# A change to a kernel

A Trainium2 kernel in raw Bass. Each change is traced through the code before it is run; then its result is given, and at the end why.

## The inputs

From the reference program:

~~~python
kernel_name = 'mk_adj_preln_d4_adj_r2_2b8be6'
~~~

The reference program's inputs, by name, type and shape:

~~~text
x: float32 [4096, 128]
adj: float32 [4096, 4096]
L0_gnn_gat_W: float32 [3, 128, 128]
L0_gnn_gat_a: float32 [3, 256, 1]
L0_gnn_edge_Wih: float32 [384, 128]
L0_gnn_edge_Whh: float32 [384, 128]
L0_gnn_edge_bih: float32 [384]
L0_gnn_edge_bhh: float32 [384]
L0_gnn_node_Wih: float32 [384, 128]
L0_gnn_node_Whh: float32 [384, 128]
L0_gnn_node_bih: float32 [384]
L0_gnn_node_bhh: float32 [384]
L1_gnn_weight: float32 [128, 128]
L1_gnn_bias: float32 [128]
L2_gnn_W: float32 [128, 128]
L2_gnn_attn_src: float32 [1, 128]
L2_gnn_attn_dst: float32 [1, 128]
L3_gnn_evals: float32 [4096]
L3_gnn_t: float32 [1]
~~~

## The kernel

This version passes the check below. Parts that the changes do not touch are left out, as marked.

~~~python
from contextlib import ExitStack, nullcontext
import concourse.bass as bass
from concourse import mybir
F32 = mybir.dt.float32
BF16 = mybir.dt.bfloat16
I32 = mybir.dt.int32
ALU = mybir.AluOpType
ACT = mybir.ActivationFunctionType
AX = mybir.AxisListType
P = 128
N = 4096
C = 128
T = N // P
CH = 512
Q = N // CH
B = CH // P
G = T // B
# ... lines 18 to 24 stand in the diff
STEEP = 2.0 ** 126
NEAR_UNIT = 2.0 ** -64
TINY = 1e-15
# ... lines 28 to 34 stand in the diff
    def __init__(self, engine, sem):
        self.engine, self.sem, self.at, self.n = engine, sem, 0, 0
    def __call__(self, instruction):
        self.n += 1
        instruction.then_inc(self.sem, 1)
        self.engine.wait_ge(self.sem, self.at + self.n)
    def also(self, instruction):
        self.n += 1
        instruction.then_inc(self.sem, 1)
    def enter(self, i, per):
        self.kept, self.per = self.at + self.n, per
        self.at, self.n = i * per + self.kept, 0
    def leave(self, times):
        assert self.n == self.per, (self.n, self.per)
        self.at, self.n = self.kept + times * self.per, 0
class Count:
    def __init__(self):
        self.at, self.n = 0, 0
    def __call__(self):
        self.n += 1
        return self.at + self.n
    def enter(self, i, per):
        self.kept, self.per = self.at + self.n, per
        self.at, self.n = i * per + self.kept, 0
    def leave(self, times):
        assert self.n == self.per, (self.n, self.per)
        self.at, self.n = self.kept + times * self.per, 0
def s_flat(s, i):
    return s[:, 3 * i:3 * i + 3, :].rearrange("p a t -> p (a t)")
def build(nc, x, adj, adjT, diag, gatW, gatWT, gata, wih, whh, bih, bhh, w1, bias1, w2, att_s, att_d,
          evals, t_in, ident_in, notI_in, sel_in, out):
    PASS_SUPPORT, PASS_MAX, PASS_HEADS, PASS_HYP, PASS_GATMAX, PASS_GAT, PASS_SPEC, PASS_BACK = range(8)
    ctx = ExitStack()
    with ctx:
        def sb(name, shape, dt=F32):
            return ctx.enter_context(nc.sbuf_tensor(name, shape, dt))
        def sem(name):
            return ctx.enter_context(nc.semaphore(name))
        banks = [ctx.enter_context(nc.psum_tensor(f"bank{i}", [P, CH], F32)) for i in range(8)]
        arena = sb("arena", [P, 188 * 256])
        def at(kb, *dims, dt=F32):
            n = 1
            for d in dims:
                n *= d
            words = n if dt == F32 else n // 2
            start = int(kb * 256)
            v = arena[:, start:start + words]
            if dt != F32:
                v = v.bitcast(dt)
            if len(dims) == 1:
                return v
            names = "abcd"[:len(dims)]
            return v.rearrange(f"p ({' '.join(names)}) -> p {' '.join(names)}", **dict(zip(names, dims)))
# ... lines 88 to 90 left out
        X = at(64, T, C)
        R = 80
        H = at(R, T, C)
        HT = at(R + 16, N)
# ... lines 95 to 100 left out
        gwT = at(R + 88, HEADS * C)
        V, VR = at(R + 90, T, 2 * HEADS), at(R + 91, T, 2 * HEADS)
        V19 = at(R + 92, T, VC, dt=BF16)
        gw = at(R + 104, HEADS * C)
# ... lines 105 to 111 left out
        nm_c = [at(R + 16 + 6 * i, HEADS, CH) for i in range(2)]
        att_c = at(R + 28, CH)
# ... lines 114 to 119 stand in the diff
        chunk = at(R + 80, CH)
        src_bc = at(R + 16, N)
        M2 = at(R, T, C)
        acc4, tmp4, h4 = (at(R + 48 + 2 * i, B, C) for i in range(3))
# ... lines 124 to 126 left out
        dst_all = [at(R + 48, N), at(R + 32, N)]
# ... lines 128 to 130 left out
        ident = sb("ident", [P, P])
        not_i = sb("not_i", [P, 15 * P], BF16)
        sel = sb("sel", [P, 8])
        wx = [sb(f"wih{i}", [P, 3 * C]) for i in range(2)]
        wh = [sb(f"whh{i}", [P, 3 * C]) for i in range(2)]
        ga = sb("ga", [P, 2 * HEADS])
        U = sb("U", [P, 2 * HEADS])
        bi = sb("bi", [P, 2, 3])
        bh = sb("bh", [P, 2, 3])
        bsum = sb("bsum", [P, 2, 3])
        w1s = sb("w1s", [P, C])
        w2s = sb("w2s", [P, C])
        avec = sb("avec", [P, 4, C])
        dg = sb("dg", [P, T])
# ... lines 145 to 154 left out
        bn, mv = sb("bn", [P, B, 6]), sb("mv", [P, B, 2])
        ln = sb("ln", [P, 4, B])
        ones = sb("ones", [P, 1])
        sup_d = nc.dram_tensor("sup_d", (P, N), F32, kind="Internal").ap()
        attT_d = nc.dram_tensor("attT_d", (P, CH + N), F32, kind="Internal").ap()
        hT_d = nc.dram_tensor("hT_d", (P, N), F32, kind="Internal").ap()
# ... lines 161 to 167 stand in the diff
            heads_ready exponents_ready att_copied gates_done gate_r gate_z gate_n_in gate_n gru_out
            gru_turned x_updated mx_done mx_copied norms_ready norms_rooted tanh_in tanh_out log_in log_out
# ... lines 170 to 173 left out
                       den_summed sums_cleared pool_settled pe_settled act_settled dve_settled""".split()
# ... lines 175 to 181 stand in the diff
        out_v = out.rearrange("(t p) c -> p t c", p=P)
# ... lines 183 to 188 left out
        def _(sp):
            def load(p, i, g, src):
                sp.wait_ge(freed[g], i + (8 * p + 1))
                dst = ring[g] if p in (PASS_MAX, PASS_GATMAX) else groups[g]
# ... lines 193 to 198 stand in the diff
                if p in (PASS_MAX, PASS_GATMAX):
                    for half in range(2):
# ... lines 201 to 211 left out
        def _(pool):
            pool.memset(ones[:], 1.0).then_inc(S["ones_ready"], 1)
# ... lines 214 to 221 stand in the diff
                loads += [(wx[i][:], wih[i]), (wh[i][:], whh[i]), (bi[:, i, :], bih[i]), (bh[:, i, :], bhh[i])]
            assert len(loads) == N_LOADS
            for dst, src in loads:
                pool.dma_start(dst, src).then_inc(S["const_loaded"], 16)
            pool.wait_ge(S["turn_copied"], G)
            pool.dma_start(hT_d, HT).then_inc(S["hT_stored"], 16)
            with pool.Fori(0, Q) as q:
                pool.wait_ge(S["support_copied"], 3 * q + 1)
                settle(pool, "pool_settled")
                pool.dma_start(sup_d[:, bass.ds(q * CH, CH)], sup_c).then_inc(S["support_stored"], 16)
            pool.wait_ge(S["edges_scaled"], 2)
# ... lines 233 to 235 left out
            pool.wait_ge(S["flag_ready"], 1)
# ... lines 237 to 245 stand in the diff
                        settle(pool, "pool_settled")
                        d = ring_all[:, bass.ds(i * (G * P) + (g * SLOT + g * P), P)]
                        pool.tensor_tensor(d, d, not_i[:, 7 * P:8 * P], ALU.mult).then_inc(S["blocks_cleared"], 1)
# ... lines 249 to 285 left out
            pool.dma_start(attT_d[:, Q * CH:], att_c).then_inc(S["att_stored"], 16)
# ... lines 287 to 296 stand in the diff
            pool.dma_start(src_bc, gat_d[0:T, :].rearrange("t p -> (t p)").partition_broadcast(P))\
                .then_inc(S["src_broadcast"], 16)
            pool.wait_ge(S["gat_rows_ready"], 2)
# ... lines 300 to 307 stand in the diff
                    if g > 1:
# ... lines 309 to 317 left out
            with pool.Fori(0, Q) as q:
                pool.wait_ge(S["ready_to_store"], q + 1)
                settle(pool, "pool_settled")
                pool.dma_start(out_v[:, bass.ds(q * B, B), :], X[:, bass.ds(q * B, B), :]).then_inc(S["out_stored"], 16)
# ... lines 322 to 328 stand in the diff
                for k in range(G):
                    pe.wait_ge(S["h_ready"], G * l + k + 1)
                    if turned[0] >= 2:
                        pe.wait_ge(S["turn_copied"], turned[0] - 1)
                    for b in range(B):
                        last = pe.transpose(banks[turned[0] % 2][:, b * P:(b + 1) * P], H[:, B * k + b, :], ident[:])
                    last.then_inc(S["tiles_turned"], 1)
# ... lines 336 to 366 left out
            for h in range(HEADS):
                last = pe.matmul(banks[4][:, 2 * h:2 * h + 2], gwT[:, h * C:(h + 1) * C], ga[:, 2 * h:2 * h + 2],
# ... lines 369 to 371 left out
            def edge_values(k):
                pe.wait_ge(S["turn_copied"], k + 1)
                for t in range(B * k, B * k + B):
                    last = pe.matmul(banks[5][:, 6 * t:6 * t + 6], HT[:, t * P:(t + 1) * P], U[:], start=True, stop=True)
                last.then_inc(S["v_ready"], 1)
            for k in turn(0):
                if k:
# ... lines 379 to 384 stand in the diff
                    for b in range(B):
                        t = B * g + b
                        first, end = t == 0, t == T - 1
                        pe.matmul(banks[2][:], H[:, t, :], groups[g][:, b, :], start=first, stop=end)
                        pe.matmul(banks[3][0:VC, :], V19[:, t, :], mask_pos[g % 2][:, b, :], start=first, stop=end)
                        last = pe.matmul(banks[4][NEG0:NEG0 + VC, :], V19[:, t, :], mask_neg[g % 2][:, b, :],
# ... lines 391 to 421 left out
            with pe.Fori(0, Q // 2) as qq:
                for i in range(2):
                    q = qq * 2 + i
                    pe.wait_ge(S["att_copied"], q + 1)
                    for k in range(G * HEADS):
# ... lines 427 to 431 left out
                        for b in range(B):
                            last = pe.matmul(banks[i][:], hW[:, B * g + b, h * C:(h + 1) * C], probs[k % 4][:, b, :],
                                             start=(k == 0 and b == 0), stop=(k == G * HEADS - 1 and b == B - 1))
                        last.then_inc(S["probs_free"], 1)
            def gates(q, cell):
# ... lines 437 to 444 stand in the diff
                    pe.matmul(bank[gate][:], wx[cell][:, gate * C:(gate + 1) * C], xin, start=True, stop=False)
                    pe.matmul(bank[gate][:], wh[cell][:, gate * C:(gate + 1) * C], HT[:, chunk_q], start=False, stop=True)
# ... lines 447 to 463 stand in the diff
                    project(k - 1, w1s[:])
            project(G - 1, w1s[:])
            def turn_normalised(q):
                pe.wait_ge(S["h_ready"], q + (2 * G + 1))
                for b in range(B):
                    last = pe.transpose(banks[5][:, b * P:(b + 1) * P], h4[:, b, :], ident[:])
                last.then_inc(S["tiles_turned"], 1)
            def project_chunk(q):
                pe.wait_ge(S["turn_copied"], q + (2 * G + 1))
                for b in range(B):
                    last = pe.matmul(banks[6][:, b * P:(b + 1) * P], hT4[:, b * P:(b + 1) * P], w2s[:], start=True, stop=True)
# ... lines 475 to 533 left out
        def _(act):
            def root(l, q):
                act.wait_ge(S["ln_var"], q + (G * l + 1))
                act.activation(ln[:, 1, :], ln[:, 0, :], ACT.Sqrt).then_inc(S["ln_sd"], 1)
            def turn_copy(l, k):
                act.wait_ge(S["tiles_turned"], G * l + k + 1)
                act.activation(HT[:, k * CH:(k + 1) * CH], banks[(G * l + k) % 2][:], ACT.Copy)\
                    .then_inc(S["turn_copied"], 1)
            def evacuate(q, p, u):
# ... lines 543 to 553 stand in the diff
            act.activation(V.rearrange("p t v -> p (t v)"), banks[5][:, 0:6 * T], ACT.Copy).then_inc(S["v_copied"], 1)
            act.wait_ge(S["sums_cleared"], 1)
            with act.Fori(0, Q) as q:
                act.wait_ge(freed[G - 1], q + 2)
                act.activation(sup_c, banks[2][:], ACT.Copy).then_inc(S["support_copied"], 1)
                act.activation(sums[0:VC, bass.ds(q * CH, CH)], banks[3][0:VC, :], ACT.Copy).then_inc(S["support_copied"], 1)
# ... lines 560 to 575 left out
            for part in range(4):
                with act.Fori(0, 2) as i:
                    for g in range(G):
# ... lines 579 to 585 left out
                        for h in range(HEADS):
# ... lines 587 to 589 left out
                            act.activation(logits[k % 3], logits[k % 3], ACT.Exp, bias=nmx[:, k:k + 1], scale=-1.0,
                                           accum_out=col).then_inc(S["logits_used"], 1)
            act.wait_ge(S["row_max_final"], 1)
            act.activation(s_flat(s, 0), s_flat(s, 0), ACT.Exp).then_inc(S["den_scaled"], 1)
            act.activation(s_flat(s, 1), s_flat(s, 1), ACT.Exp).then_inc(S["den_scaled"], 1)
            act.wait_ge(S["den_ready"], 1)
# ... lines 596 to 601 stand in the diff
            with act.Fori(0, Q // 2) as qq:
                for i in range(2):
                    q = qq * 2 + i
                    for k in range(G * HEADS):
                        act.wait_ge(S["exponents_ready"], q * (G * HEADS * B) + B * (k + 1))
                        flat = probs[k % 4].rearrange("p b i -> p (b i)")
# ... lines 608 to 613 left out
                        if k == 16:
                            with act.If(qq) if i == 0 else nullcontext():
                                act.wait_ge(S["att_stored"], q * 16)
# ... lines 617 to 622 stand in the diff
                    act.wait_ge(S["gates_done"], n + 1)
                    if q:
# ... lines 625 to 644 stand in the diff
            row_tanh(s, 8, 8)
# ... lines 646 to 658 left out
                act.wait_ge(S["tiles_turned"], q + (2 * G + 1))
# ... lines 660 to 669 left out
            for half in range(2):
                with act.Fori(0, 4) as i:
                    for g in range(G):
                        act.wait_ge(loaded[g], i * 16 + 16 * (8 * PASS_GATMAX + 4 * half + 1))
                        act.wait_ge(S["signs_used"], i * G + (4 * G * half + g + 1))
# ... lines 675 to 677 left out
                        act.wait_ge(S["signs_ready"], i * G + (4 * G * half + g + 1))
                        act.sem_inc(freed[g], 1)
            act.wait_ge(S["gat_cols_turned"], 3)
            act.wait_ge(S["gat_rows_stored"], 16)
            act.activation(rows[0:2 * T, :], banks[2][0:2 * T, 0:P], ACT.Copy).then_inc(S["gat_rows_ready"], 1)
            act.wait_ge(S["dst_loaded"], 32)
            def slopes(q, g, first):
                if g >= 4 or not first:
                    act.wait_ge(S["gat_w_free"], q * G + (g - 3))
                    act.wait_ge(S["gat_summed"], q * (G - 1) + (max(g - 4, 1) if g >= 4 else g - 3))
                    settle(act, "act_settled")
                for b in range(B):
                    act.activation(gat_p[g % 4][:, b, :], dst_all[1][:, bass.ds(q * CH, CH)], ACT.Identity, scale=1.0,
                                   bias=s[:, 8, B * g + b:B * g + b + 1]).then_inc(S["gat_slope_ready"], 1)
# ... lines 692 to 697 left out
            def store_chunk(q):
# ... lines 699 to 702 left out
                act.activation(s[:, 6, :][:, bass.ds(q * B, B)], banks[4][:, 0:B], ACT.Copy).then_inc(S["acc_used"], 1)
            def attention(q, first, more):
                for g in range(G):
# ... lines 706 to 711 stand in the diff
                    act.activation(flat, flat, ACT.Exp).then_inc(S["gat_exp_ready"], 1)
                    if not first:
                        if g == 2:
                            copy_chunk(q - 1)
                        if g == 3:
                            copy_denominators(q - 1)
                        if g == 6:
                            store_chunk(q - 1)
# ... lines 720 to 725 left out
            copy_denominators(Q - 1)
# ... lines 727 to 734 stand in the diff
            act.wait_ge(S["exp_out"], Q + 1)
            with act.Fori(0, Q) as q:
                evacuate(q, PASS_SPEC, 2)
                for b in range(B):
                    last = act.activation(M1[:, bass.ds(q * B + b, 1), :].rearrange("p b c -> p (b c)"),
                                          banks[1][:, b * C:(b + 1) * C], ACT.Copy,
                                          scale=s[:, 7, :][:, bass.ds(q * B + b, 1)])
# ... lines 742 to 747 left out
        def _(dve):
# ... lines 749 to 751 left out
            def wide(col):
                return col.unsqueeze(2).broadcast_to([P, T, C])
            def sc(i):
                return s[:, i, :]
            def ts(o, a, s1, s2, op0, op1=ALU.bypass):
                ch(v.tensor_scalar(o, a, s1, s2, op0, op1) if s2 is not None else v.tensor_scalar(o, a, s1, None, op0))
            def tt(o, a, b_, op):
                ch(v.tensor_tensor(o, a, b_, op))
            def x_tile(q, b):
                return X[:, bass.ds(q * B + b, 1), :].rearrange("p b c -> p (b c)")
            def variances(l, q):
                settle(dve, "dve_settled")
                for b in range(B):
                    (ch if b == B - 1 else ch.also)(v.bn_stats(bn[:, b, :], x_tile(q, b)))
                settle(dve, "dve_settled")
# ... lines 767 to 780 stand in the diff
                v.tensor_scalar(h_of, h_of, 0.0, None, ALU.max).then_inc(S["h_ready"], 1)
                dve.wait_ge(S["h_ready"], q + (G * l + 1))
            for q in range(Q):
                if q % 2 == 0:
# ... lines 785 to 795 stand in the diff
                dst = V19[:, :, 1 + 6 * part:7 + 6 * part]
# ... lines 797 to 799 left out
                else:
                    v.tensor_copy(dst, src).then_inc(S["v19_ready"], 1)
            def clear_diagonal(q, g):
                diag_ap = diagonal_blocks(g)
                m = not_i[:, bass.ds(q * P + (7 - g) * P, P)].unsqueeze(1).broadcast_to([P, B, P])
                ch(v.tensor_tensor(diag_ap, diag_ap, m, ALU.mult))
# ... lines 806 to 811 stand in the diff
                    dve.wait_ge(loaded[g], q * 16 + 16)
# ... lines 813 to 817 left out
                    v.tensor_scalar(mask_pos[g % 2], groups[g], 0.0, None, ALU.is_gt).then_inc(S["masks_ready"], 1)
# ... lines 819 to 824 stand in the diff
                dve.wait_ge(S["edge_cols_turned"], q + 1)
                v.tensor_copy(ecol[:, B * q:B * q + B, 0:7],
                              banks[6 + q % 2][:, 0:8 * B].rearrange("p (b k) -> p b k", k=8)[:, :, 0:7])\
                    .then_inc(S["edge_cols_copied"], 1)
# ... lines 829 to 840 left out
            v.tensor_scalar(ep[0:3, :], ep[0:3, :], -NEAR_UNIT, None, ALU.mult).then_inc(S["edges_scaled"], 1)
            v.tensor_scalar(dd, dd, -NEAR_UNIT, None, ALU.mult).then_inc(S["edges_scaled"], 1)
# ... lines 843 to 848 left out
            def rooted(ins):
                ins.then_inc(S["norms_ready"], 1)
                dve.wait_ge(S["norms_rooted"], roots())
# ... lines 852 to 872 left out
# ... lines 873 to 878 stand in the diff
            ts(sc(13), sc(13), TINY, None, ALU.max)
# ... lines 880 to 885 left out
            y2 = s[:, 16, 0:1]
            dve.wait_ge(S["logits_used"], 3)
# ... lines 888 to 894 stand in the diff
                    for g in range(G):
                        dve.wait_ge(loaded[g], i * 16 + 16 * (8 + 2 * part + 1))
                        if on_diagonal:
                            dve.wait_ge(S["blocks_cleared"], i * G + (2 * G * half + g + 1))
# ... lines 899 to 902 left out
                        def masked_logits(h, mask, e_row):
# ... lines 904 to 906 left out
                            v.tensor_tensor_reduce(logits[k % 3], mask, e_row, FAR_UNIT, FAR,
# ... lines 908 to 913 stand in the diff
# ... lines 914 to 944 left out
            def heads_chunk(q, qq, i):
# ... lines 946 to 986 left out
                dve.wait_ge(S["exponents_ready"], q * (last * B) + last * B)
                v.sem_inc(S["nm_used"], 1)
            with dve.Fori(0, Q // 2) as qq:
                ch.enter(qq, 2 * G)
                neg.enter(qq, 2 * G * HEADS * (B + 1))
                for i in range(2):
# ... lines 993 to 1006 stand in the diff
                    r, z, t_, h_new = gr[cell], gz[cell], gt[cell], gn[cell]
                    dve.wait_ge(S["gate_r"], n + 1)
                    ts(r, r, 0.5, 0.5, ALU.mult, ALU.add)
# ... lines 1010 to 1041 stand in the diff
            over(s, 8, 6, 4)
# ... lines 1043 to 1050 stand in the diff
            ts(sc(11), sc(9), y2, None, ALU.add)
# ... lines 1052 to 1054 left out
            ts(sc(13), sc(13), TINY, None, ALU.max)
            ts(sc(10), sc(10), -1.0, 1.0, ALU.mult, ALU.add)
# ... lines 1057 to 1074 stand in the diff
            def wide4(col):
                return col.unsqueeze(2).broadcast_to([P, B, C])
# ... lines 1077 to 1128 left out
            ts(sc(3), sc(3), float(N) - 0.5, -BIG, ALU.is_gt, ALU.mult)
            tt(sc(2), sc(2), sc(3), ALU.max)
            tt(sc(4), sc(1), sc(2), ALU.subtract)
            ts(sc(5), sc(1), SLOPE, None, ALU.mult)
            v.tensor_tensor(sc(5), sc(5), sc(2), ALU.subtract).then_inc(S["gat_max_done"], 1)
            dve.wait_ge(S["dst_loaded"], 32)
            def scores(q, g):
                buf = gat_p[g % 4]
                for b in range(B):
                    dve.wait_ge(S["gat_slope_ready"], q * (G * B) + (B * g + b + 1))
                    v.scalar_tensor_tensor(buf[:, b, :], dst_all[0][:, bass.ds(q * CH, CH)], s[:, 0, B * g + b:B * g + b + 1],
                                           buf[:, b, :], ALU.add, ALU.max).then_inc(S["gat_logit_ready"], 1)
            def weights(q, g):
# ... lines 1142 to 1145 left out
                    .then_inc(S["gat_w_ready"], 1)
# ... lines 1147 to 1163 stand in the diff
            dve.wait_ge(S["chunk_stored"], 2 * Q)
# ... lines 1165 to 1179 stand in the diff
            with dve.Fori(0, Q) as q:
                dve.wait_ge(S["chunk_turned"], q + (3 * Q + 1))
                settle(dve, "dve_settled")
                x4 = X[:, bass.ds(q * B, B), :]
                v.tensor_tensor(x4, x4, banks[1][:].rearrange("p (b c) -> p b c", b=B), ALU.add).then_inc(S["ready_to_store"], 1)
# ... lines 1185 to 1194 left out
    not_i = np.ones((P, 15 * P), ml_dtypes.bfloat16)
    not_i[:, 7 * P:8 * P] = 1 - np.eye(P)
    sel = np.zeros((P, 8), np.float32)
    sel[0, 3] = 1
# ... lines 1199 to 1225 left out
~~~

## The check

Each version is built for the chip and then run in the instruction-level simulator with its race detector on. The run must end, and the outputs must be finite and agree with the reference within bounds. A version can fail by a data race, a semaphore race, a deadlock, NaN or inf, wrong values, a read of memory that it has not written, or a refusal by the build. The simulator fills memory that was never written with NaN and refuses most reads of bytes that still belong to an earlier tile. The race detector takes semaphore waits and drains, with what follows from them, as order. Queue order serves between TensorE's matmuls and transposes, except in the row-tile case below; on another engine it does not order a compute instruction's write after an earlier compute instruction's read, whatever the distance. It also counts as data races, when nothing orders them, two engines on one PSUM bank and 32-partition quadrant, reads included; two matmuls from different row tiles of one tiling mode into one bank and quadrant; and two Pool instructions in which different Q7 cores both read or both write the same 16 partitions, the cores being counted from each operand's start partition. A wait on an engine's compute instruction covers its earlier compute instructions. Most reads of SBUF or PSUM bytes last written under another tensor's name are refused, padding included.

## Change 1, to the kernel above

~~~diff
--- before.py
+++ after.py
@@ -18,7 +18,7 @@
 SLOT = B * CH
 HALF = N // 2
 HEADS = 3
-N_LOADS = 22
+N_LOADS = 18
 FAR = 3e38
 BIG = 1e30
 FAR_UNIT = 2.0 ** 64
@@ -28,7 +28,7 @@
 MAXNORM = 1.0 - 1e-5
 CLIP = 1.0 - 2.0 ** -23
 SLOPE = 0.2
-LINKS_3, LINKS_5 = 54, 20
+LINKS_3, LINKS_5 = 54, 18
 NEG0 = 32
 VC = 1 + 3 * 2 * HEADS
 class Chain:
@@ -114,6 +114,8 @@
         supT, attT = at(R + 32, N), at(R + 48, N)
         gr, gz, gn, gt = ([at(R + 64 + 8 * cell + 2 * i, CH) for cell in range(2)] for i in range(4))
         so = [at(R + 80 + 2 * i, CH) for i in range(2)]
+        x_add = at(R + 84, CH)
+        junk = at(R + 86, B, C)
         M1 = at(R + 32, T, C)
         TMP = at(R + 48, T, C)
         ACC = at(R + 64, T, C)
@@ -161,7 +163,7 @@
         e_d = nc.dram_tensor("e_d", (2 * HEADS, N), F32, kind="Internal").ap()
         nm_d = nc.dram_tensor("nm_d", (HEADS * T, P), F32, kind="Internal").ap()
         gat_d = nc.dram_tensor("gat_d", (3 * T, P), F32, kind="Internal").ap()
-        names = """const_loaded dve_chain neg_chain edges_scaled blocks_cleared edge_cols_copied ln_var ln_sd h_ready tiles_turned turn_copied u_ready v_ready v_copied
+        names = """const_loaded first_loaded d_broadcast x_added gru_scaled ln_factors squares_ready dve_chain neg_chain edges_scaled blocks_cleared edge_cols_copied ln_var ln_sd h_ready tiles_turned turn_copied u_ready v_ready v_copied
             v19_ready masks_ready support_copied support_stored edges_summed edges_ready edges_stored
             edge_cols_turned flag_ready e_broadcast logits_ready logits_used row_max_final den_scaled
             den_ready nm_turned nm_rows_ready nm_stored nm_used hw_ready hw_copied probs_ready probs_free
@@ -175,7 +177,7 @@
         S = {n: sem(n) for n in names}
         loaded = [sem(f"tile_loaded{i}") for i in range(G)]
         nm_loaded = [sem(f"nm_loaded{i}") for i in range(2)]
-        cells_loaded = [sem(f"cells_loaded{i}") for i in range(2)]
+        cells_loaded = [sem(f"cells_loaded{i}") for i in range(Q // 2)]
         x_loaded = [sem(f"x_loaded{i}") for i in range(4)]
         freed = [sem(f"tile_freed{i}") for i in range(G)]
         x_v = x.rearrange("(t p) c -> p t c", p=P)
@@ -193,6 +195,8 @@
                 sp.dma_start(dst, src).then_inc(loaded[g], 16)
             for k in range(4):
                 sp.dma_start(X[:, G * k:G * k + G, :], x_v[:, G * k:G * k + G, :]).then_inc(x_loaded[k], 16)
+            for dst, src in ((ident[:], ident_in), (gwT, gatWT), (ga[:], gata), (not_i[:], notI_in)):
+                sp.dma_start(dst, src).then_inc(S["first_loaded"], 16)
             for g in range(G):
                 sp.sem_inc(freed[g], 1)
             for p in range(8):
@@ -214,8 +218,7 @@
             for name, n in (("logits_used", 3), ("probs_free", 4)):
                 for _ in range(n):
                     pool.engine_nop().then_inc(S[name], 1)
-            loads = [(ident[:], ident_in), (not_i[:], notI_in), (sel[:], sel_in),
-                     (gw, gatW), (gwT, gatWT), (ga[:], gata), (w1s[:], w1), (w2s[:], w2),
+            loads = [(sel[:], sel_in), (gw, gatW), (w1s[:], w1), (w2s[:], w2),
                      (avec[:, 0, :], bias1), (avec[:, 1, :], att_s), (avec[:, 2, :], att_d),
                      (dg[:], diag), (ev[:], evals), (tv[:], t_in)]
             for i in range(2):
@@ -237,9 +240,10 @@
             for half in range(2):
                 if half:
                     pool.wait_ge(S["logits_ready"], 4 * G * HEADS)
+                    pool.wait_ge(S["d_broadcast"], 16 * HEADS)
                 for r in range(2 * HEADS):
                     pool.dma_start(e_bc[:, r, :], e_d[r, half * HALF:(half + 1) * HALF].partition_broadcast(P))\
-                        .then_inc(S["e_broadcast"], 16)
+                        .then_inc(S["e_broadcast" if r < HEADS else "d_broadcast"], 16)
                 with pool.Fori(0, 2) as i:
                     for g in range(G):
                         pool.wait_ge(loaded[g], i * 16 + 16 * (8 + 6 * half + 1))
@@ -287,10 +291,14 @@
             pool.wait_ge(S["att_stored"], 16 * Q)
             pool.wait_ge(S["support_stored"], 16 * Q)
             pool.wait_ge(S["nm_used"], Q)
-            for i in range(2):
-                half = slice(i * HALF, (i + 1) * HALF)
+            for i in range(Q // 2):
+                piece = slice(2 * i * CH, 2 * (i + 1) * CH)
                 for dst, src in ((HT, hT_d), (supT, sup_d), (attT, attT_d[:, CH:])):
-                    pool.dma_start(dst[:, half], src[:, half]).then_inc(cells_loaded[i], 16)
+                    pool.dma_start(dst[:, piece], src[:, piece]).then_inc(cells_loaded[i], 16)
+            for q in range(Q):
+                pool.wait_ge(S["gru_scaled"], q + 1)
+                x4, scaled4 = X[:, B * q:B * q + B, :], x_add.rearrange("p (b c) -> p b c", b=B)
+                pool.tensor_tensor(x4, x4, scaled4, ALU.add).then_inc(S["x_added"], 1)
             pool.wait_ge(S["gat_rows_ready"], 1)
             pool.dma_start(gat_d[0:T, :], rows[0:T, :]).then_inc(S["gat_rows_stored"], 16)
             pool.wait_ge(S["gat_rows_stored"], 16)
@@ -300,8 +308,9 @@
             pool.dma_start(gat_d[T:3 * T, :], rows[0:2 * T, :]).then_inc(S["gat_rows_stored"], 16)
             pool.wait_ge(S["gat_rows_stored"], 32)
             dst_v = gat_d[T:3 * T, :].rearrange("(h t) p -> h (t p)", h=2)
-            for h in range(2):
-                pool.dma_start(dst_all[h], dst_v[h, :].partition_broadcast(P)).then_inc(S["dst_loaded"], 16)
+            for piece in (slice(0, CH), slice(CH, N)):
+                for h in range(2):
+                    pool.dma_start(dst_all[h][:, piece], dst_v[h, piece].partition_broadcast(P)).then_inc(S["dst_loaded"], 16)
             def sum_weights(q, first):
                 for g in range(1, G):
                     pool.wait_ge(S["gat_w_ready"], q * G + (g + 1))
@@ -322,7 +331,7 @@
             pool.wait_ge(S["out_stored"], 16 * Q)
         @block.tensor
         def _(pe):
-            pe.wait_ge(S["const_loaded"], 16 * N_LOADS)
+            pe.wait_ge(S["first_loaded"], 64)
             pe.wait_ge(S["ones_ready"], 1)
             turned = [0]
             def turn(l):
@@ -379,6 +388,7 @@
                     edge_values(k - 1)
             edge_values(G - 1)
             pe.wait_ge(S["v19_ready"], 1)
+            pe.wait_ge(S["const_loaded"], 16 * N_LOADS)
             with pe.Fori(0, Q) as q:
                 for g in range(G):
                     pe.wait_ge(S["masks_ready"], q * (2 * G) + 2 * (g + 1))
@@ -437,8 +447,8 @@
                 n = 2 * q + cell
                 if q:
                     pe.wait_ge(S["gru_out"], n - 1)
-                    if cell == 1:
-                        pe.wait_ge(S["x_updated"], q)
+                    if cell == 0 and q >= 2:
+                        pe.wait_ge(S["gru_scaled"], q - 1)
                 bank, chunk_q = banks[4 * cell:4 * cell + 4], slice(q * CH, (q + 1) * CH)
                 xin = (supT, attT)[cell][:, chunk_q]
                 for gate in range(2):
@@ -447,17 +457,17 @@
                 pe.matmul(bank[2][:], wx[cell][:, 2 * C:], xin, start=True, stop=True)
                 pe.matmul(bank[3][:], wh[cell][:, 2 * C:], HT[:, chunk_q], start=True, stop=True).then_inc(S["gates_done"], 1)
             def turn_gru(q):
-                pe.wait_ge(S["gru_out"], 2 * q + 2)
-                for b in range(B):
-                    last = pe.transpose(banks[7][:, b * P:(b + 1) * P], so[q % 2][:, b * P:(b + 1) * P], ident[:])
+                pe.wait_ge(S["gru_out"], min(2 * q + 3, 2 * Q))
+                for b in range(B):
+                    last = pe.transpose(banks[3][:, b * P:(b + 1) * P], so[q % 2][:, b * P:(b + 1) * P], ident[:])
                 last.then_inc(S["gru_turned"], 1)
             for q in range(Q):
-                if q % 4 == 0:
-                    pe.wait_ge(cells_loaded[q // 4], 48)
+                if q % 2 == 0:
+                    pe.wait_ge(cells_loaded[q // 2], 48)
                 gates(q, 0)
+                gates(q, 1)
                 if q:
                     turn_gru(q - 1)
-                gates(q, 1)
             turn_gru(Q - 1)
             for k in turn(1):
                 if k:
@@ -543,11 +553,12 @@
                 act.wait_ge(freed[G - 1], q + (8 * p + 2))
                 act.activation(chunk, banks[0][:], ACT.Copy).then_inc(S["chunk_evacuated"], 1)
                 act.wait_ge(S["chunk_turned"], q + (8 * u + 1))
-            act.wait_ge(S["u_ready"], 1)
-            act.activation(U[:], banks[4][:, 0:6], ACT.Copy).then_inc(S["u_ready"], 1)
             for q in range(Q):
                 root(0, q)
-                if q:
+                if q == 0:
+                    act.wait_ge(S["u_ready"], 1)
+                    act.activation(U[:], banks[4][:, 0:6], ACT.Copy).then_inc(S["u_ready"], 1)
+                else:
                     turn_copy(0, q - 1)
             turn_copy(0, Q - 1)
             act.wait_ge(S["v_ready"], G)
@@ -596,6 +607,7 @@
             act.activation(nmf[:, 1, :], nmf[:, 1, :], ACT.Ln).then_inc(S["den_scaled"], 1)
             act.wait_ge(S["nm_turned"], 1)
             act.activation(rows[:], banks[0][0:HEADS * T, 0:P], ACT.Copy).then_inc(S["nm_rows_ready"], 1)
+            act.wait_ge(S["d_broadcast"], 2 * 16 * HEADS)
             for t in range(T):
                 act.wait_ge(S["hw_ready"], t + 1)
                 act.activation(hW[:, t, :], banks[1 + t % 2][:, 0:HEADS * C], ACT.Copy).then_inc(S["hw_copied"], 1)
@@ -617,6 +629,31 @@
                                 settle(act, "act_settled")
             act.wait_ge(S["probs_free"], Q * G * HEADS + 4)
             act.activation(att_c, banks[1][:], ACT.Copy, scale=1.0 / HEADS).then_inc(S["att_copied"], 1)
+            def scale_chunk(q):
+                act.wait_ge(S["gru_turned"], q + 1)
+                if q:
+                    act.wait_ge(S["x_added"], q)
+                for b in range(B):
+                    last = act.activation(x_add[:, b * C:(b + 1) * C], banks[3][:, b * C:(b + 1) * C], ACT.Copy,
+                                          scale=dg[:, B * q + b:B * q + b + 1])
+                last.then_inc(S["gru_scaled"], 1)
+            def relu_chunk(q):
+                act.wait_ge(S["ln_factors"], q + 1)
+                for b in range(B):
+                    t = B * q + b
+                    last = act.activation(H[:, t, :], X[:, t, :], ACT.Relu, bias=ln[:, 2, b:b + 1], scale=ln[:, 1, b:b + 1])
+                last.then_inc(S["h_ready"], 1)
+                act.wait_ge(S["h_ready"], G + q + 1)
+                row_squares(3, H, q)
+            squared = Count()
+            def row_squares(i, rows_of, q):
+                n = squared()
+                if n > 1:
+                    act.wait_ge(S["squares_ready"], n - 1)
+                for b in range(B):
+                    t = B * q + b
+                    last = act.activation(junk[:, b, :], rows_of[:, t, :], ACT.Square, accum_out=s[:, i, t:t + 1])
+                last.then_inc(S["squares_ready"], 1)
             for q in range(Q):
                 for cell in range(2):
                     n, bank = 2 * q + cell, banks[4 * cell:4 * cell + 4]
@@ -625,20 +662,30 @@
                         act.wait_ge(S["gru_out"], n - 1)
                     act.activation(gr[cell], bank[0][:], ACT.Tanh, bias=bsum[:, cell, 0:1], scale=0.5).then_inc(S["gate_r"], 1)
                     act.activation(gz[cell], bank[1][:], ACT.Tanh, bias=bsum[:, cell, 1:2], scale=0.5).then_inc(S["gate_z"], 1)
-                    if cell == 1 and q:
-                        root(1, q - 1)
+                    if cell == 0 and q >= 2:
+                        root(1, q - 2)
                     act.wait_ge(S["gate_n_in"], n + 1)
                     act.activation(gn[cell], gt[cell], ACT.Tanh, bias=bi[:, cell, 2:3]).then_inc(S["gate_n"], 1)
+                    if cell == 0 and q:
+                        scale_chunk(q - 1)
+                        if q >= 2:
+                            relu_chunk(q - 2)
+            root(1, Q - 2)
+            scale_chunk(Q - 1)
+            relu_chunk(Q - 2)
             root(1, Q - 1)
+            relu_chunk(Q - 1)
+            def project_copy(k):
+                act.wait_ge(S["mx_done"], k + 1)
+                act.activation(M1[:, B * k:B * k + B, :].rearrange("p b c -> p (b c)"), banks[2 + k % 2][:], ACT.Copy)\
+                    .then_inc(S["mx_copied"], 1)
+                act.wait_ge(S["mx_copied"], k + 1)
+                row_squares(5, M1, k)
             for k in range(G):
                 turn_copy(1, k)
                 if k:
-                    act.wait_ge(S["mx_done"], k)
-                    act.activation(M1[:, B * k - B:B * k, :].rearrange("p b c -> p (b c)"), banks[2 + (k - 1) % 2][:], ACT.Copy)\
-                        .then_inc(S["mx_copied"], 1)
-            act.wait_ge(S["mx_done"], G)
-            act.activation(M1[:, T - B:T, :].rearrange("p b c -> p (b c)"), banks[2 + (G - 1) % 2][:], ACT.Copy)\
-                .then_inc(S["mx_copied"], 1)
+                    project_copy(k - 1)
+            project_copy(G - 1)
             row_root(s, 3, 4)
             row_root(s, 5, 6)
             row_log(s)
@@ -706,6 +753,8 @@
                     if g < G - 1:
                         slopes(q, g + 1, first)
                     elif more:
+                        if first:
+                            act.wait_ge(S["dst_loaded"], 64)
                         slopes(q + 1, 0, False)
                     act.wait_ge(S["gat_logit_ready"], q * (G * B) + B * (g + 1))
                     flat = gat_p[g % 4].rearrange("p b i -> p (b i)")
@@ -727,8 +776,9 @@
             store_chunk(Q - 1)
             with act.Fori(0, Q) as q:
                 act.wait_ge(S["exp_in"], q + 1)
-                act.activation(tmp4.rearrange("p b c -> p (b c)"), tmp4.rearrange("p b c -> p (b c)"), ACT.Exp)\
-                    .then_inc(S["exp_out"], 1)
+                flat = TMP[:, bass.ds(q * B, B), :].rearrange("p b c -> p (b c)")
+                act.activation(flat, flat, ACT.Exp).then_inc(S["exp_out"], 1)
+            with act.Fori(0, Q) as q:
                 root(3, q)
             act.wait_ge(S["exp_in"], Q + 1)
             act.activation(s[:, 7, :], s[:, 7, :], ACT.Exp).then_inc(S["exp_out"], 1)
@@ -767,14 +817,24 @@
                 for b in range(B):
                     (ch if b == B - 1 else ch.also)(v.bn_aggr(mv[:, b, :], bn[:, b, :]))
                 v.tensor_scalar(ln[:, 0, :], mv[:, :, 1], 1e-5, None, ALU.add).then_inc(S["ln_var"], 1)
-            def normalise(l, q, h_of):
+            def factors(l, q, last=True):
                 r, nb = ln[:, 1, :], ln[:, 2, :]
                 dve.wait_ge(S["ln_sd"], q + (G * l + 1))
+                if last:
+                    dve.wait_ge(S["h_ready"], G * l + q)
                 ch(v.reciprocal(r, r))
                 tt(ln[:, 3, :], r, r, ALU.mult)
                 ch(v.scalar_tensor_tensor(ln[:, 3, :], ln[:, 3, :], -0.5, ln[:, 0, :], ALU.mult, ALU.mult))
                 ch(v.scalar_tensor_tensor(r, ln[:, 3, :], 1.5, r, ALU.add, ALU.mult))
-                ch(v.scalar_tensor_tensor(nb, mv[:, :, 0], -1.0, r, ALU.mult, ALU.mult))
+                final = v.scalar_tensor_tensor(nb, mv[:, :, 0], -1.0, r, ALU.mult, ALU.mult)
+                if last:
+                    final.then_inc(S["ln_factors"], 1)
+                    dve.wait_ge(S["ln_factors"], q + 1)
+                else:
+                    ch(final)
+            def normalise(l, q, h_of):
+                r, nb = ln[:, 1, :], ln[:, 2, :]
+                factors(l, q, last=False)
                 for b in range(B):
                     (ch if b == B - 1 else ch.also)(v.tensor_scalar(h_of[:, b, :], x_tile(q, b), r[:, b:b + 1], nb[:, b:b + 1],
                                                                     ALU.mult, ALU.add))
@@ -785,11 +845,8 @@
                     dve.wait_ge(x_loaded[q // 2], 16)
                 variances(0, q)
                 normalise(0, q, H[:, B * q:B * q + B, :])
-            dve.wait_ge(S["const_loaded"], 16 * N_LOADS)
             ch(v.memset(V19, 1.0))
             v.memset(sums, 0.0).then_inc(S["sums_cleared"], 1)
-            tt(bsum[:], bi[:], bh[:], ALU.add)
-            ts(bsum[:], bsum[:], 0.5, None, ALU.mult)
             dve.wait_ge(S["v_copied"], 1)
             for part in range(3):
                 src = V if part == 0 else VR
@@ -806,6 +863,7 @@
             def diagonal_blocks(g):
                 step = CH + P
                 return arena[:, g * SLOT:g * SLOT + B * step].rearrange("p (b k) -> p b k", k=step)[:, :, 0:P]
+            dve.wait_ge(S["first_loaded"], 64)
             with dve.Fori(0, Q) as q:
                 ch.enter(q, G)
                 for g in range(G):
@@ -819,6 +877,7 @@
                     v.tensor_scalar(mask_neg[g % 2], groups[g], 0.0, None, ALU.is_lt)\
                         .then_inc(S["masks_ready"], 1)
             ch.leave(Q)
+            dve.wait_ge(S["const_loaded"], 16 * N_LOADS)
             dve.wait_ge(S["support_stored"], 16 * Q)
             dve.wait_ge(freed[G - 1], Q + 1)
             def copy_cols(q):
@@ -873,6 +932,8 @@
             def over(s_, o, a, b_):
                 ch(v.reciprocal(s_[:, 12, :], s_[:, b_, :]))
                 tt(s_[:, o, :], s_[:, a, :], s_[:, 12, :], ALU.mult)
+            tt(bsum[:], bi[:], bh[:], ALU.add)
+            ts(bsum[:], bsum[:], 0.5, None, ALU.mult)
             ch(v.tensor_tensor(avec[:, 3, :], avec[:, 0, :], avec[:, 0, :], ALU.mult))
             ch(v.memset(sc(13), 0.0))
             rooted(v.tensor_reduce(s[:, 13, 0:1], avec[:, 3, :], AX.X, ALU.add))
@@ -888,7 +949,7 @@
             for part in range(4):
                 half, on_diagonal = part // 2, part in (0, 3)
                 if part % 2 == 0:
-                    dve.wait_ge(S["e_broadcast"], 16 * 2 * HEADS * (half + 1))
+                    dve.wait_ge(S["e_broadcast"], 16 * HEADS * (half + 1))
                 with dve.Fori(0, 2) as i:
                     ch.enter(i, G // 2 + 1)
                     neg.enter(i, G // 2 + G * HEADS * 2)
@@ -908,6 +969,7 @@
                                                    ALU.add, ALU.min, nmx[:, k:k + 1]).then_inc(S["logits_ready"], 1)
                         settle(dve, "dve_settled")
                         with dve.If(any_negative):
+                            dve.wait_ge(S["d_broadcast"], 16 * HEADS * (half + 1))
                             if g % 2:
                                 neg(v.tensor_scalar(no_edge, ring[g], 0.0, None, ALU.is_equal))
                             for h in range(HEADS):
@@ -993,14 +1055,6 @@
                     heads_chunk(qq * 2 + i, qq, i)
             ch.leave(Q // 2)
             neg.leave(Q // 2)
-            def update(q):
-                dve.wait_ge(S["gru_turned"], q + 1)
-                d = dg[:, B * q:B * q + B].unsqueeze(2).broadcast_to([P, B, C])
-                turned = gt[0].rearrange("p (b c) -> p b c", b=B)
-                ch(v.tensor_tensor(turned, banks[7][:].rearrange("p (b c) -> p b c", b=B), d, ALU.mult))
-                v.tensor_tensor(X[:, B * q:B * q + B, :], X[:, B * q:B * q + B, :], turned, ALU.add).then_inc(S["x_updated"], 1)
-                dve.wait_ge(S["x_updated"], q + 1)
-                variances(1, q)
             for q in range(Q):
                 for cell in range(2):
                     n, bank = 2 * q + cell, banks[4 * cell:4 * cell + 4]
@@ -1010,32 +1064,38 @@
                     ch(v.scalar_tensor_tensor(t_, bank[3][:], bh[:, cell, 2:3], r, ALU.add, ALU.mult))
                     v.tensor_tensor(t_, t_, bank[2][:], ALU.add).then_inc(S["gate_n_in"], 1)
                     dve.wait_ge(S["gate_z"], n + 1)
-                    ts(z, z, 0.5, 0.5, ALU.mult, ALU.add)
                     dve.wait_ge(S["gate_n"], n + 1)
                     tt(t_, HT[:, q * CH:(q + 1) * CH], h_new, ALU.subtract)
-                    tt(t_, t_, z, ALU.mult)
+                    ch(v.scalar_tensor_tensor(t_, z, 1.0, t_, ALU.add, ALU.mult))
                     if cell == 0:
                         if q >= 2:
                             dve.wait_ge(S["gru_turned"], q - 1)
-                        v.tensor_tensor(so[q % 2], t_, h_new, ALU.add).then_inc(S["gru_out"], 1)
-                        dve.wait_ge(S["gru_out"], n + 1)
+                        v.scalar_tensor_tensor(so[q % 2], t_, 0.5, h_new, ALU.mult, ALU.add).then_inc(S["gru_out"], 1)
                     else:
-                        tt(t_, t_, h_new, ALU.add)
+                        ch(v.scalar_tensor_tensor(t_, t_, 0.5, h_new, ALU.mult, ALU.add))
+                        dve.wait_ge(S["gru_out"], n)
                         v.tensor_tensor(so[q % 2], so[q % 2], t_, ALU.add).then_inc(S["gru_out"], 1)
                     if cell == 0 and q:
-                        update(q - 1)
+                        if q >= 2:
+                            factors(1, q - 2)
                     elif q:
-                        normalise(1, q - 1, H[:, B * q - B:B * q, :])
-            update(Q - 1)
-            normalise(1, Q - 1, H[:, T - B:T, :])
+                        dve.wait_ge(S["x_added"], q)
+                        variances(1, q - 1)
+            factors(1, Q - 2)
+            dve.wait_ge(S["x_added"], Q)
+            variances(1, Q - 1)
+            factors(1, Q - 1)
             def squares(o, a, tmp):
                 tt(tmp, a, a, ALU.mult)
                 rooted(v.tensor_reduce(o, tmp, AX.X, ALU.add))
-            squares(sc(3), H, TMP)
-            dve.wait_ge(S["mx_copied"], G)
-            tt(TMP, M1, M1, ALU.mult)
-            ch(v.tensor_reduce(sc(5), TMP, AX.X, ALU.add))
-            rooted(v.tensor_copy(sc(17), sc(5)))
+            for k in range(G):
+                tiles = slice(B * k, B * k + B)
+                dve.wait_ge(S["mx_copied"], k + 1)
+                tt(TMP[:, tiles, :], M1[:, tiles, :], avec[:, 3, :].unsqueeze(1).broadcast_to([P, B, C]), ALU.mult)
+                ch(v.tensor_reduce(sc(17)[:, tiles], TMP[:, tiles, :], AX.X, ALU.add))
+            dve.wait_ge(S["squares_ready"], 2 * G)
+            rooted(v.tensor_copy(sc(18), sc(3)))
+            rooted(v.tensor_copy(sc(18), sc(5)))
             ts(sc(4), sc(4), TINY, None, ALU.max)
             ts(sc(6), sc(6), TINY, None, ALU.max)
             artanh(s, 4, 7)
@@ -1043,8 +1103,6 @@
             tanhed(v.tensor_tensor(sc(8), sc(8), sc(7), ALU.mult))
             ts(sc(8), sc(8), MAXNORM, None, ALU.min)
             over(s, 7, 8, 6)
-            tt(TMP, M1, y, ALU.mult)
-            ch(v.tensor_reduce(sc(17), TMP, AX.X, ALU.add))
             tt(sc(9), sc(17), sc(7), ALU.mult)
             ts(sc(9), sc(9), 2.0, 1.0, ALU.mult, ALU.add)
             tt(sc(10), sc(8), sc(8), ALU.mult)
@@ -1057,18 +1115,26 @@
             ch(v.reciprocal(sc(12), sc(13)))
             tt(sc(14), sc(11), sc(12), ALU.mult)
             tt(sc(15), sc(10), sc(12), ALU.mult)
-            tt(M1, M1, wide(sc(14)), ALU.mult)
-            tt(TMP, y, wide(sc(15)), ALU.mult)
-            tt(M1, M1, TMP, ALU.add)
-            squares(sc(3), M1, TMP)
+            tt(sc(3), sc(14), sc(5), ALU.mult)
+            tt(sc(9), sc(15), sc(17), ALU.mult)
+            ch(v.scalar_tensor_tensor(sc(3), sc(9), 2.0, sc(3), ALU.mult, ALU.add))
+            tt(sc(3), sc(3), sc(14), ALU.mult)
+            tt(sc(9), sc(15), sc(15), ALU.mult)
+            ch(v.scalar_tensor_tensor(sc(3), sc(9), y2, sc(3), ALU.mult, ALU.add))
+            rooted(v.tensor_scalar(sc(3), sc(3), 0.0, None, ALU.max))
             ts(sc(4), sc(4), TINY, None, ALU.max)
             ts(sc(5), sc(4), MAXNORM, None, ALU.min)
             artanh(s, 5, 7)
             over(s, 7, 7, 4)
+            tt(sc(14), sc(14), sc(7), ALU.mult)
+            tt(sc(15), sc(15), sc(7), ALU.mult)
             for g in range(G):
                 tiles = slice(B * g, B * g + B)
-                v.tensor_tensor(M1[:, tiles, :], M1[:, tiles, :], sc(7)[:, tiles].unsqueeze(2).broadcast_to([P, B, C]), ALU.mult)\
-                    .then_inc(S["tangent_ready"], 1)
+                def factor(i):
+                    return sc(i)[:, tiles].unsqueeze(2).broadcast_to([P, B, C])
+                ch.also(v.tensor_tensor(M1[:, tiles, :], M1[:, tiles, :], factor(14), ALU.mult))
+                tt(TMP[:, tiles, :], avec[:, 3, :].unsqueeze(1).broadcast_to([P, B, C]), factor(15), ALU.mult)
+                v.tensor_tensor(M1[:, tiles, :], M1[:, tiles, :], TMP[:, tiles, :], ALU.add).then_inc(S["tangent_ready"], 1)
             dve.wait_ge(S["tangent_ready"], G)
             def c4(i):
                 return s4[:, i, :]
@@ -1147,17 +1213,20 @@
                 if g:
                     dve.wait_ge(S["gat_w_ready"], q * G + g)
                     v.sem_inc(freed[g - 1], 1)
-            def attention(q, more):
+            def attention(q, more, first=False):
                 for g in range(G):
                     if g < G - 1:
                         scores(q, g + 1)
                     elif more:
+                        if first:
+                            dve.wait_ge(S["dst_loaded"], 64)
                         scores(q + 1, 0)
                     weights(q, g)
                 dve.wait_ge(S["gat_w_ready"], q * G + G)
                 v.sem_inc(freed[G - 1], 1)
             scores(0, 0)
-            with dve.Fori(0, Q - 1) as q:
+            attention(0, True, True)
+            with dve.Fori(1, Q - 1) as q:
                 attention(q, True)
             attention(Q - 1, False)
             dve.wait_ge(S["acc_used"], Q)
@@ -1165,15 +1234,19 @@
             ts(sc(6), sc(6), 1e-8, None, ALU.add)
             ch(v.reciprocal(sc(6), sc(6)))
             with dve.Fori(0, Q) as q:
+                ch.enter(q, 2)
+                tiles = bass.ds(q * B, B)
+                tt(ACC[:, tiles, :], ACC[:, tiles, :], wide4(sc(6)[:, tiles]), ALU.mult)
+                v.tensor_scalar(TMP[:, tiles, :], ACC[:, tiles, :], 0.0, None, ALU.min).then_inc(S["exp_in"], 1)
+                ch(v.scalar_tensor_tensor(X[:, tiles, :], ACC[:, tiles, :], 0.0, X[:, tiles, :], ALU.max, ALU.add))
+            ch.leave(Q)
+            with dve.Fori(0, Q) as q:
                 ch.enter(q, LINKS_5)
-                x4, out4 = X[:, bass.ds(q * B, B), :], ACC[:, bass.ds(q * B, B), :]
-                tt(out4, out4, wide4(sc(6)[:, bass.ds(q * B, B)]), ALU.mult)
-                v.tensor_scalar(tmp4, out4, 0.0, None, ALU.min).then_inc(S["exp_in"], 1)
-                ch(v.scalar_tensor_tensor(x4, out4, 0.0, x4, ALU.max, ALU.add))
+                tiles = bass.ds(q * B, B)
                 dve.wait_ge(S["exp_out"], q + 1)
-                ch(v.scalar_tensor_tensor(x4, tmp4, -1.0, x4, ALU.add, ALU.add))
+                ch(v.scalar_tensor_tensor(X[:, tiles, :], TMP[:, tiles, :], -1.0, X[:, tiles, :], ALU.add, ALU.add))
                 variances(3, q)
-                normalise(3, q, H[:, bass.ds(q * B, B), :])
+                normalise(3, q, H[:, tiles, :])
             ch.leave(Q)
             ts(tv[:], tv[:], 1e-8, -1.0, ALU.max, ALU.mult)
             v.tensor_scalar(sc(7), ev[:], tv[:, 0:1], None, ALU.mult).then_inc(S["exp_in"], 1)
~~~

### Trace

1. Hunks in order.
- N_LOADS 22→18 and LINKS_5 20→18.
- New views `x_add` (R+84) and `junk` (R+86).
- Six new semaphore names, and `cells_loaded` grows to 4.
- SP loads ident, gwT, ga and not_i on `first_loaded`; the Pool list shrinks.
- `e_broadcast` is split, with `d_broadcast` for rows 3..5.
- HT, supT and attT load in four pieces; Pool adds `x_add` into X.
- `dst_all` loads in two pieces per row on `dst_loaded`.
- PE: first_loaded and const_loaded waits, GRU order, `turn_gru` moved to bank 3.
- ACT: U copy moved, d_broadcast wait, `scale_chunk`, `relu_chunk`, `row_squares`, `project_copy`, a 64 wait in attention, Exp on TMP.
- DVE: `factors`, constant waits moved, new gate arithmetic, `update` removed, squares and Möbius norm rewritten, attention(0) peeled, final loop split.

2. Constants. The Pool list is sel, gw, w1s, w2s, three avec, dg, ev, tv, which is 10, plus 8 cell loads: 18. SP issues four loads, so `pe.wait_ge(S["first_loaded"], 64)` is the full total. DVE waits for 64 before not_i. Pool's use of not_i comes after `edges_scaled`, which DVE increments after that wait. PE takes 16*18 before the support loop, and DVE takes it before the moved bsum lines. ACT's dg read follows `gru_turned`, behind PE's wait. Closed.

3. Chain counts. In the last DVE loop, one scalar_tensor_tensor + 8 in variances + 5 in factors + 4 in normalise = 18, equal to LINKS_5. The loop before it has tt and one ch = 2, as `ch.enter(q, 2)`. Normalise with `last=False` still contributes 9, so LINKS_3 is undisturbed.

4. e/d split. Each half gives 3*16 = 48 on each semaphore. Can the second half's increments meet the first half's wait? Pool takes `logits_ready` 96, which DVE reaches only after e 48, and `d_broadcast` 48 before issuing half 1. Each wait is on the whole group outstanding. ACT takes 96 before writing hW. The placement of e_bc and probs is left out, so nothing is concluded about other later writers there.

5. GRU loads. Piece i is columns 1024*i to 1024*i+1023, with three DMAs on its own semaphore, and PE waits for 48 on `cells_loaded[q // 2]`. Every wait is for the complete group. Closed.

6. Bank 3. At q=1, PE issues gates(1,0), gates(1,1), then turn_gru(0), which waits gru_out 3: DVE has finished reading bank 3 for n=2. ACT scales chunk 0 and raises gru_scaled to 1; gates(2,0) waits for 1. In the middle, gates(5,0) waits gru_scaled 4, the scaling of chunk 3 turned in trip 4. At the end turn_gru(7) waits only gru_out 16. Could scale_chunk(6) still read bank 3? gru_out 16 needs gate_r of n=15, which ACT issues after scale_chunk(6). A wait on an engine's compute instruction covers its earlier compute instructions, so that closes.

7. Deadlock in the GRU. At q=2, ACT runs root(1,0), whose ln_var came from DVE at q=1 cell 1, then gate_n. DVE then writes gru_out 5, PE does turn_gru(1), ACT scale_chunk(1), Pool adds chunk 1. DVE factors(1,0) needs h_ready 8, already there; ACT relu_chunk(0) follows ln_factors 1. In cell 1 DVE waits x_added 2 and gets it. At the tail, factors(1,6), x_added 8, variances(1,7), factors(1,7) alternate with the ACT roots and relus in the same order. No cycle.

8. Hazards in the GRU. `x_add` is rewritten after `x_added` q. `ln` row 1 is rewritten by root only after relu_chunk's own h_ready wait. gt[1] is rewritten after gate_r, behind ACT's gru_out n-1. so[q%2] in cell 1 is read after `dve.wait_ge(S["gru_out"], n)`, 2q+1. The gate formula 0.5*(z+1)*t + h equals the former sigmoid form. Pool's add uses SBUF operands, legal.

9. Squares and norm. junk is rewritten after squares_ready n-1; total 8+8 = 2G. `rooted` is called twice for the squares and once for the norm, as ACT's three row_root calls there expect. The squared norm 14²·|M1|² + 2·14·15·(M1·y) + 15²·y2 matches the replaced expression if avec row 3 is y and sc(5), sc(14), sc(15), sc(17) survive artanh; those lines, and the extent of `s` for index 18, are left out. The tangent loop's `ch.also` is covered by the next ch wait.

10. `dst_loaded`. Pool runs
`for piece in (slice(0, CH), slice(CH, N)):` / `for h in range(2):` / `...then_inc(S["dst_loaded"], 16)`.
Four DMAs are issued in a row: h0 narrow, h1 narrow, h0 wide, h1 wide. Nothing in the loop waits. The total is 64. ACT keeps `act.wait_ge(S["dst_loaded"], 32)` before slopes(0,0), and DVE keeps `dve.wait_ge(S["dst_loaded"], 32)` before scores(0,0).

11. Does 32 mean that both narrow pieces have landed? The Trainium skill, on DMA, says that each of 16 engines posts its own +1 as its share finishes, and that when DMAs in flight share a semaphore, later ones' early completions can fill an earlier one's count; an intermediate value does not tell which bytes landed. For example, 15 increments from each narrow DMA and one from each wide one make 32 with two narrow shares missing. Does issue order on the Pool queue rescue it? The same page says that DMAs through one engine or queue are not ordered in completion.

12. Does another wait close it? Before the loop Pool waits `gat_rows_stored` 32, which orders only the source. The 64 wait comes in attention's first pass at g = 7, after chunk 0 of dst_all has been read by both engines. Nothing between the narrow and wide DMAs holds the wide ones until the 32 has been seen. So a wait at 32 can be met by increments of different DMAs. In the passing form 32 was the total, so the same line was sound. Step 4's split and step 5's four semaphores avoid just this; here it is not avoided.

13. Final ELU. The first DVE loop waits on nothing from ACT, so eight exp_in arrive, ACT exponentiates TMP and then serves root(3,q). exp_in Q+1 still comes from sc(7). TMP lies on dst_all[0], whose last reads precede acc_used. Closed.

14. The GRU rearrangement holds on the printed lines. The first certain fault is the partial wait on `dst_loaded`: 32 of 64 with four DMAs in flight on one semaphore. The ordering defect is in the program on every schedule, whichever DMA happens to finish first. The unordered read of dst_all behind it is its consequence. The forecast is a semaphore race at that wait.

Verdict before the run: it fails with a semaphore race (chance of passing: 7 in 100).

### Result

The version failed with a semaphore race.

~~~text
SemaphoreRace: Activation (I-4917) waits for semaphore $172 dst_loaded >= 32, which can be met by Pool (I-1303) (incremented it to 16), Pool (I-1304) (incremented it to 32) and also by Pool (I-1305) (incremented it to 48), Pool (I-1306) (incremented it to 64): on hardware the wait may pass after either.
~~~

## Trying a fix

Steps 10 to 12 found this fault. I-1303 and I-1304 are the narrow DMAs and I-1305 and I-1306 the wide ones; Activation (I-4917) is the `dst_loaded` wait for 32, and the DVE wait for 32 shares the defect. The wide DMAs must be ordered after the count of 32, which one Pool wait does for both engines.

~~~diff
--- before.py
+++ after.py
@@ -310,4 +310,6 @@
             dst_v = gat_d[T:3 * T, :].rearrange("(h t) p -> h (t p)", h=2)
             for piece in (slice(0, CH), slice(CH, N)):
+                if piece.start:
+                    pool.wait_ge(S["dst_loaded"], 32)
                 for h in range(2):
                     pool.dma_start(dst_all[h][:, piece], dst_v[h, piece].partition_broadcast(P)).then_inc(S["dst_loaded"], 16)
~~~

The wide increments now follow the narrow ones that the waits for 32 count, so both engines' waits are exact, and 64 remains the total. The new wait depends only on two DMAs already issued, so it adds no cycle. No semaphore or chain count changes. The remaining risk is a fault hidden behind this one, in left-out lines around the GRU, the squares or the final loops. Chance of passing: 83 in 100.

The patched version passed the check.

The run confirms that one Pool wait between the narrow and wide pieces removes the race for both engines; it was not run on a chip. The patch cures the fault and keeps both pieces, but gives up the overlap of narrow and wide DMAs in flight. "The wide DMAs must be ordered after the count of 32" is too strict: separate semaphores for the pieces would also make each wait whole.

## Why change 1 failed

The rule comes from the message and from the Trainium skill's DMA page: a wait for part of what DMAs in flight add to one semaphore does not tell which of them have landed. Before the change, 32 was the full total of the two `dst_loaded` DMAs, which protected the same two lines.

A run on a chip could give wrong values: early increments of the wide DMAs can complete 32 while part of a narrow piece has not landed, so columns of chunk 0 would be read stale (not run).

The trace in hindsight. Steps 10 to 12 decided it, and they hold. The example in step 11 recounts: 15 + 15 + 1 + 1 = 32. Step 2's 10 + 8 = 18 and step 3's 1 + 8 + 5 + 4 = 18 agree with the constants. Steps 4 and 9 rested in part on left-out lines and said so. The patched version keeps the `e_broadcast`/`d_broadcast` split, the GRU order, the rewritten squares and norm and the split final loop, so the doubts of steps 4 and 9 are settled for the check only.

To carry over. When a DMA load is cut into more pieces on one semaphore, compare every wait with the new total in flight; a wait below it must be raised to that total, or the pieces that it does not count need a semaphore of their own, or must be issued after that wait or after the increments that it counts.
